# A change to a kernel

A Trainium2 kernel in raw Bass. Each change is traced through the code before it is run; then its result is given, and at the end why.

## The inputs

From the reference program:

~~~python
kernel_name = 'mk_flamingo_gated_d2_seqx_r8_9b69f9'
~~~

The reference program's inputs, by name, type and shape:

~~~text
x: float32 [32, 64, 128]
ctx_1024: float32 [32, 64, 128]
g_xattn: float32 [2]
g_ffn: float32 [2]
L0_xattn_Wq: float32 [128, 128]
L0_xattn_bq: float32 [128]
L0_xattn_Wk: float32 [128, 128]
L0_xattn_bk: float32 [128]
L0_xattn_Wv: float32 [128, 128]
L0_xattn_bv: float32 [128]
L0_xattn_Wo: float32 [128, 128]
L0_xattn_bo: float32 [128]
L0_ffn_Wr: float32 [128, 8]
L0_ffn_W1: float32 [8, 128, 512]
L0_ffn_b1: float32 [8, 512]
L0_ffn_W2: float32 [8, 512, 128]
L0_ffn_b2: float32 [8, 128]
L1_xattn_Wq: float32 [128, 128]
L1_xattn_bq: float32 [128]
L1_xattn_Wk: float32 [128, 128]
L1_xattn_bk: float32 [128]
L1_xattn_Wv: float32 [128, 128]
L1_xattn_bv: float32 [128]
L1_xattn_Wo: float32 [128, 128]
L1_xattn_bo: float32 [128]
L1_ffn_w_gate: float32 [352, 128]
L1_ffn_w_up: float32 [352, 128]
L1_ffn_w_down: float32 [128, 352]
~~~

## The kernel

This version passes the check below. Parts that the changes do not touch are left out, as marked.

~~~python
from contextlib import ExitStack
import numpy as np
import concourse.bass as bass
from concourse import mybir
F32 = mybir.dt.float32
I32 = mybir.dt.int32
ALU = mybir.AluOpType
ACT = mybir.ActivationFunctionType
AX = mybir.AxisListType.X
P = 128
B, S, D = 32, 64, 128
TILES = B * S // P
# ... lines 13 to 16 left out
MT = 3
# ... lines 18 to 20 left out
G4 = TILES // 4
PAIRS = TILES // 2
RPT = 2
MOE_TILES = (B * TOPK + E * (RPT - 1)) // RPT
SLOTS = RPT * MOE_TILES
# ... lines 26 to 30 left out
ROWS = B + SPARE
# ... lines 32 to 53 left out
class Steps:
# ... lines 55 to 58 left out
    def did(self, ins):
        ins.then_inc(self.sem, 1)
        self.n += 1
        return ins
# ... lines 63 to 69 left out
    def step(self, ins):
        self.did(ins)
        self.settle()
def build(nc, a):
    with ExitStack() as ctx:
        def sb(name, cols, dt=F32):
            return ctx.enter_context(nc.sbuf_tensor("s_" + name, [P] + list(cols), dt))
        x = sb("x", [TILES, D])
        xn = sb("xn", [TILES, D])
        xt = sb("xt", [ROWS * S])
        ctxS = sb("ctxT", [ROWS * S])
        ctxN = sb("ctxN", [TILES, D])
# ... lines 82 to 88 stand in the diff
                return v
            names = "abcdef"[:len(shape)]
            return v.rearrange(f"p ({' '.join(names)}) -> p {' '.join(names)}", **dict(zip(names, shape)))
        def carve(start, *shape):
            return shaped(region[:, start:start + int(np.prod(shape))], shape)
        taken = [0]
        def sm(*shape):
            lo = taken[0]
            taken[0] += int(np.prod(shape))
            return shaped(small[:, lo:taken[0]], shape)
        def pc(name, parts=P):
            lo, hi = COL[name]
            return par[0:parts, lo:hi]
# ... lines 102 to 104 left out
        acc = shaped(ctxS[:], (ROWS, S))
# ... lines 106 to 126 left out
        wguT, wdT = carve(24320, 2 * MT * P), carve(25088, MT, D)
# ... lines 128 to 136 left out
        y1 = carve(27904, 4, P)
# ... lines 138 to 140 left out
        hT = [carve(7040 + 2 * MT * P * i, 2, MT, P) for i in range(2)]
        stats, mv, ve, rstd = sm(TILES, 6), sm(TILES, 2), sm(TILES), sm(TILES)
        negmean, shift, spare = sm(TILES), sm(TILES), sm(1)
        tg, b64 = sm(4), sm(3, 8)
        mx = [sm(H) for _ in range(2)]
        pooled, lg, lmax, lidx, lidf = sm(B), sm(E), sm(8), sm(8).bitcast(mybir.dt.uint32), sm(2)
        ld, le, lw = sm(1), sm(1), sm(2)
        ls = sm(1)
        oh, mem, wt, wtT = sm(2, E), sm(E), sm(E), sm(B)
        tcol, tend, base2, rank = sm(NCOL), sm(MOE_TILES), sm(E), sm(E)
        slot_t, slot_k, ohs, ohb, ohw = sm(2, E), sm(2), sm(2, SLOTS), sm(SLOTS), sm(SLOTS)
# ... lines 152 to 170 stand in the diff
        xn_d xv_done xm_done xd_done xq_done xqt_done xqt_used gate_done gu_done sg_done hh_done hv_done hm_done hd_done hq_done ht_done ht_used dn_done x4_done out_done dve_d""".split()
        m = {n: ctx.enter_context(nc.semaphore(n)) for n in names}
        x_sem, ctx_sem = [m["ld_x0"], m["ld_x1"]], [m["ld_ctx0"], m["ld_ctx1"]]
        w_sem = [m[f"w{i}"] for i in range(6)]
# ... lines 175 to 184 stand in the diff
            dve.tensor_scalar(negmean[:, g0:g1], mv[:, g0:g1, 0], -1.0, None, ALU.mult).then_inc(m["ve_ready"], 1)
            dve.tensor_scalar(ve[:, g0:g1], mv[:, g0:g1, 1], EPS, None, ALU.add).then_inc(m["ve_ready"], 1)
        def normalise(eng, g0, g1, done, nth):
            eng.wait_ge(m["rstd_ready"], nth)
            for t in range(g0, g1):
                if eng is nc.scalar:
                    ins = eng.activation(xn[:, t, :], x[:, t, :], ACT.Identity, bias=shift[:, t:t + 1], scale=rstd[:, t:t + 1])
                else:
                    ins = eng.tensor_scalar(xn[:, t, :], x[:, t, :], rstd[:, t:t + 1], shift[:, t:t + 1], ALU.mult, ALU.add)
                ins.then_inc(done, 1)
        def powers(pool, g0, g1):
            ln["pool"] += 1
            pool.wait_ge(m["ve_ready"], 2 * ln["pool"])
            pool.tensor_tensor(rstd[:, g0:g1], ve[:, g0:g1], pc("half")[:, g0:g1], ALU.pow).then_inc(m["pow_done"], 1)
            pool.wait_ge(m["pow_done"], ln["pool"])
            pool.tensor_tensor(shift[:, g0:g1], negmean[:, g0:g1], rstd[:, g0:g1], ALU.mult).then_inc(m["rstd_ready"], 1)
# ... lines 201 to 219 left out
        def _(sp):
# ... lines 221 to 242 left out
            for q in range(PAIRS):
                sp.wait_ge(m["x4_done"], q + 1)
                sp.dma_start(out[q], x[:, 2 * q:2 * q + 2, :]).then_inc(m["out_done"], 16)
            sp.wait_ge(m["out_done"], 16 * PAIRS)
        @block.gpsimd
        def _(pool):
# ... lines 249 to 253 left out
            pool.memset(acc[:, B:ROWS, :], 0.0).then_inc(m["spare_zero"], 1)
            def bias_rows():
                pool.wait_ge(m["ld_rest"], 16)
                pool.tensor_copy(bvrep, pc("bv_col")[:, H:H + 1].broadcast_to([P, P])).then_inc(m["bias_rows"], 1)
                pool.tensor_copy(borow, pc("ident")[:, H:H + 1].broadcast_to([P, P])).then_inc(m["bias_rows"], 1)
            def head_blocks(g):
# ... lines 260 to 262 left out
                for j in range(8):
                    pool.tensor_scalar(kbd[g % 2][:, j, :], cols, hmask[:, j:j + 1], None, ALU.mult).then_inc(m["kbd_done"], 1)
            pool.wait_ge(m["hmask_ready"], 2)
            for r in range(2 * G4):
# ... lines 267 to 270 left out
                dst = (kT if r < G4 else qT)[:, 8 * (r % G4):8 * (r % G4) + 8, :]
                pool.tensor_tensor(dst, rt[r % 2][0], rt[r % 2][1], ALU.add).then_inc(m["rope_sum"], 1)
                if r == 3:
                    bias_rows()
            def bias_added(g):
                pool.wait_ge(m["xn_a_late" if g >= 2 else "xn_a"], 4 * (g % 2) + 4)
                pool.wait_ge(m["bias_ready"], 1)
                pool.tensor_tensor(x[:, 4 * g:4 * g + 4, :], x[:, 4 * g:4 * g + 4, :],
                                   bout.unsqueeze(1).broadcast_to([P, 4, D]), ALU.add).then_inc(m["x_biased"], 1)
# ... lines 280 to 289 left out
            pool.wait_ge(m["tr2_used"], G4)
# ... lines 291 to 302 left out
            pool.wait_ge(m["wsc_ready"], 1)
            pool.tensor_tensor(blocks(wv), blocks(wnat), spread(win, NB_W), ALU.mult).then_inc(m["wv_ready"], 1)
            gather(6, 7)
            pool.wait_ge(m["wabs_ready"], 1)
            pool.tensor_tensor(blocks(wm), blocks(wm), spread(win, NB_W), ALU.mult).then_inc(m["wm_ready"], 1)
            gather(7, 8)
            pool.wait_ge(m["wm_ready"], 1)
            pool.tensor_scalar(wm, wm, FINE, 1.5, ALU.mult, ALU.max).then_inc(m["wm_ready"], 1)
            gather(8, 10)
            pool.wait_ge(m["wv_ready"], 1)
            pool.wait_ge(m["wm_ready"], 2)
            pool.tensor_tensor(wd_, wm, wv, ALU.subtract).then_inc(m["wm_ready"], 1)
            gather(10, 11)
            pool.wait_ge(m["wm_ready"], 3)
            pool.tensor_tensor(wd_, wm, wd_, ALU.subtract).then_inc(m["wm_ready"], 1)
            gather(11, 12)
            pool.wait_ge(m["wm_ready"], 4)
            fp4_unscale(pool, wd_, wsc, NB_W, wv).then_inc(m["wq_ready"], 1)
# ... lines 321 to 326 stand in the diff
                pool.tensor_tensor(of1[:, 2 * q:2 * q + 2, :], of1[:, 2 * q:2 * q + 2, :], of2[:, 2 * q:2 * q + 2, :],
                                   ALU.add).then_inc(m["of_ready"], 1)
            def x_unscale(g):
                pool.wait_ge(m["xd_done"], g + 1)
                fp4_unscale(pool, qd[g % 2], xsc[g % 2], 4 * D // BLK, qv[g % 2]).then_inc(m["xq_done"], 1)
# ... lines 332 to 352 left out
        def _(act):
# ... lines 354 to 359 left out
            act.activation(tg, pc("gate"), ACT.Tanh).then_inc(m["gates"], 1)
            def values_kept(r):
                act.wait_ge(m["v_done"], r + 1)
                for half in range(2):
                    rows = slice(S * half, S * half + S)
                    src = ps[rows, 4 + r % 2, :].rearrange("p (b c h d) -> p b c h d", b=4, c=8, h=2)[:, :, :, half, :]
                    lo = (HD + 1) * half
                    act.copy(vbd[rows, 4 * r:4 * r + 4, :, lo:lo + HD], src).then_inc(m["v_used"], 1)
            def x_transposed(g):
                act.wait_ge(m["tr1"], g + 1)
                act.copy(xt[:, 512 * g:512 * g + 512], ps[:, 6 + g % 2, :]).then_inc(m["tr1_used"], 1)
# ... lines 371 to 377 left out
            def second_blocks(first):
# ... lines 379 to 381 left out
                for j in range(first, first + 4):
                    act.activation(kbd[1][:, j, :], cols, ACT.Identity, scale=hmask[:, j:j + 1]).then_inc(m["kbd_second"], 1)
# ... lines 384 to 391 left out
            def exponent(t):
                act.wait_ge(m["s_sub"], t + 1)
                act.activation(pr[t % 2], ssub[t % 2].rearrange("p h s -> p (h s)"), ACT.Exp, scale=scale).then_inc(m["exp_done"], 1)
# ... lines 395 to 399 left out
            def output_turned(t):
                act.wait_ge(m["at_done"], t + 1)
                act.copy(anT[t % 2], ps[:, 6 + t % 2, 2 * P:3 * P]).then_inc(m["at_copied"], 1)
            def context_turned(g):
                act.wait_ge(m["cf_done"], g + 1)
                act.copy(ctxF[:, 512 * g:512 * g + 512], ps[:, CTX_BANK[g], :]).then_inc(m["cf_used"], 1)
            def tokens_turned(g):
                act.wait_ge(m["tr2"], g + 1)
                act.copy(xt[:, 512 * g:512 * g + 512], ps[:, g, :]).then_inc(m["tr2_used"], 1)
            def kv_turned(n):
                act.wait_ge(m["kv_done"], n + 1)
                z, bank = (kf, 6 + n % 2) if n < G4 else (vf, 2 + n % 2)
                act.copy(z[:, 8 * (n % G4):8 * (n % G4) + 8].rearrange("p b c s -> p (b c s)"), ps[:, bank, :]).then_inc(m["kv_used"], 1)
# ... lines 413 to 436 left out
            act.copy(acc[:, 0:B, :], ps[:, 2, 0:B].unsqueeze(2).broadcast_to([P, B, S])).then_inc(m["acc_ready"], 1)
            kv_turned(1)
            def gelu(j):
                act.wait_ge(m["h_done"], j + 1)
                for c in range(FC):
                    ins = act.activation(hg[j % 3][:, c, :], ps[:, j % 3, RPT * S * c:RPT * S * (c + 1)], ACT.Gelu,
                                         bias=wbuf[j % 6][:, FF + FC * D + c:FF + FC * D + c + 1])
                ins.then_inc(m["hg_done"], 1)
            preload(ACT.Gelu)
            for j in range(MOE_TILES):
                gelu(j)
                if j == 6:
                    act.wait_ge(m["ld_ffn"], 16)
                    act.activation(wm, wnat, ACT.Abs).then_inc(m["wabs_ready"], 1)
            preload(ACT.Exp)
# ... lines 452 to 458 stand in the diff
            def heads_turned(k):
                act.wait_ge(m["hs_done"], k + 1)
                act.copy(cfs, ps[:, 4:6, 0:P]).then_inc(m["hs_read"], 1)
                act.wait_ge(m["hs_turned"], k + 1)
                act.copy(cfT.rearrange("p a b -> p (a b)"), ps[:, 6, 0:2 * P]).then_inc(m["cf_ready"], 1)
# ... lines 464 to 466 left out
            def turn_gx(k):
                act.wait_ge(m["lags_turned"], k + 1)
                if k:
                    act.wait_ge(m["g_done"], 4 * k)
                act.copy(gx, ps[:, 6, 0:P].rearrange("p (t h) -> p t h", h=H).unsqueeze(3).broadcast_to([P, TILES // 2, H, HD])
# ... lines 472 to 483 stand in the diff
            heads_turned(1)
            kv_turned(4)
            turn_gx(0)
# ... lines 487 to 497 left out
            def turned_x(g):
# ... lines 499 to 501 left out
                act.copy(xqT[g % 2], ps[:, 0, :]).then_inc(m["xqt_used"], 1)
# ... lines 503 to 505 left out
            def magnitude(q):
                act.wait_ge(m["hv_done"], q + 1)
                if q >= 2:
                    act.wait_ge(m["hd_done"], q - 1)
                act.activation(hm[q % 2], hh[q % 2].rearrange("p a n -> p (a n)"), ACT.Abs, scale=FINE).then_inc(m["hm_done"], 1)
            def x_magnitude(g):
                act.wait_ge(m["xv_done"], g + 1)
# ... lines 513 to 536 stand in the diff
                    turned_x(q // 2 + 1)
        @block.vector
        def _(dve):
            st = Steps(dve, m["dve_a"])
# ... lines 541 to 543 left out
            dve.tensor_reduce(hsum, pc("ident").rearrange("p (h d) -> p h d", d=HD), AX, ALU.add).then_inc(m["hmask_ready"], 1)
            dve.wait_ge(m["hmask_ready"], 1)
            dve.tensor_tensor(hmask, hsum[:, 0:8], hsum[:, 8:H], ALU.add).then_inc(m["hmask_ready"], 1)
            for r in range(2 * G4):
# ... lines 548 to 555 left out
                for j, table in enumerate(("cos", "sin")):
                    dve.scalar_tensor_tensor(
                        rt[r % 2][j], ps[:, 2 * (r % 2) + j, :].rearrange("p (b s) -> p b s", s=S), par[:, col + j:col + j + 1],
                        pc(table).unsqueeze(1).broadcast_to([P, 8, S]), ALU.add, ALU.mult).then_inc(m["rope_half"], 1)
                if r in (2, 5):
                    dve.wait_ge(m["rope_sum"], 1)
                    dve.wait_ge(m["hmask_ready"], 2)
                    for j in range(0 if r == 2 else 4, 4 if r == 2 else 8):
                        dve.tensor_scalar(kbd[0][:, j, :], kT[:, 0:8, :].rearrange("p b s -> p (b s)"), hmask[:, j:j + 1], None,
                                          ALU.mult).then_inc(m["kbd_first"], 1)
# ... lines 566 to 574 left out
            def subtract(t):
# ... lines 576 to 578 left out
                else:
                    dve.wait_ge(m["rope_sum"], 2 * G4 - 1 + t)
# ... lines 581 to 585 left out
            def divide(t):
                dve.wait_ge(m["rl_done"], t + 1)
                dve.tensor_tensor(an[t % 2].rearrange("p (h d) -> p h d", d=HD), values_out(t % 2)[:, :, 0:HD],
                                  rl[t % 2].unsqueeze(2).broadcast_to([P, H, HD]), ALU.mult).then_inc(m["an_done"], 1)
            def add_out(t):
                dve.wait_ge(m["y_done"], t + 1)
                dve.wait_ge(m["x_biased"], t // 4 + 1)
                dve.scalar_tensor_tensor(x[:, t, :], ps[:, 6 + t % 2, 3 * P:4 * P], tg[:, 0:1], x[:, t, :],
                                         ALU.mult, ALU.add).then_inc(m["x1_done"], 1)
# ... lines 595 to 598 left out
            dve.tensor_scalar(bout, ps[:, 4, 0:D], tg[:, 0:1], None, ALU.mult).then_inc(m["bias_ready"], 1)
            row_max(1)
            subtract(1)
            for t in range(TILES):
# ... lines 603 to 610 left out
                if t in (9, 13, 15):
                    g0, g1 = {9: (0, 8), 13: (8, 12), 15: (12, 15)}[t]
                    dve.wait_ge(m["x1_done"], g1)
                    ln_stats(dve, st, g0, g1)
                if t == 14:
                    normalise(dve, 8, 12, m["xn_b_late"], 4)
            add_out(TILES - 1)
# ... lines 618 to 623 stand in the diff
                dve.tensor_reduce(pooled[:, 8 * g:8 * g + 8], xt[:, 512 * g:512 * g + 512].rearrange("p (b s) -> p b s", s=S),
                                  AX, ALU.add).then_inc(m["pooled_ready"], 1)
            pool_group(0)
            normalise(dve, TILES - 1, TILES, m["xn_b_late"], 6)
# ... lines 628 to 631 left out
            sr.step(dve.tensor_scalar(lg[0:B], ps[0:B, 1, 0:E], 1.0 / S, None, ALU.mult))
# ... lines 633 to 638 left out
            dve.tensor_tensor(mem[0:B], oh[0:B, 0, :], oh[0:B, 1, :], ALU.add).then_inc(m["route_in"], 1)
# ... lines 640 to 643 left out
            dve.tensor_scalar(tcol[0:E], tcol[0:E], 1.5 * 2 ** 23, 1.5 * 2 ** 23, ALU.add, ALU.subtract).then_inc(m["route_in"], 1)
# ... lines 645 to 659 left out
            dve.tensor_tensor(ohb[0:B], ohs[0:B, 0, :], ohs[0:B, 1, :], ALU.add).then_inc(m["route_in"], 1)
# ... lines 661 to 672 left out
            dve.scalar_tensor_tensor(wt[0:B], oh[0:B, 1, :], lw[0:B, 1:2], wt[0:B], ALU.mult, ALU.add).then_inc(m["wt_ready"], 1)
            dve.scalar_tensor_tensor(ohw[0:B], ohs[0:B, 1, :], lw[0:B, 1:2], ohw[0:B], ALU.mult, ALU.add).then_inc(m["wt_ready"], 1)
# ... lines 675 to 677 left out
            dve.tensor_copy(wB, ps[:, 1, 0:SLOTS]).then_inc(m["weights_spread"], 1)
# ... lines 679 to 685 left out
            def collect(j, rows):
                dve.wait_ge(m["y2_done"], j + 1)
                if j:
                    dve.wait_ge(m["acc_done"], RPT * j)
                for k, b in enumerate(rows):
                    row = acc[:, bass.ds(b, 1), :].rearrange("p a s -> p (a s)")
                    w = wB[:, RPT * j + k:RPT * j + k + 1]
                    dve.scalar_tensor_tensor(row, ps[:, 4 + j % 2, S * k:S * k + S], w, row, ALU.mult, ALU.add).then_inc(m["acc_done"], 1)
            rows = rows_of(0)
            for i in range(CODES):
# ... lines 696 to 699 left out
                if i == 1:
                    dve.wait_ge(m["ld_ffn"], 16)
                    sr.did(dve.tensor_reduce(wmx, blocks(wnat), AX, ALU.max, apply_absolute_value=True))
                if i == 2:
                    sr.settle()
                    sr.step(dve.tensor_scalar(wsc, wmx, FINE / 6.0, FINE * 1e-12, ALU.mult, ALU.max))
                    sr.did(dve.reciprocal(win, wsc))
                if i == 3:
                    sr.settle()
                    dve.tensor_scalar(win, win, 1.0 - 2.0 ** -24, None, ALU.mult).then_inc(m["wsc_ready"], 1)
            dve.wait_ge(m["acc_done"], SLOTS)
            dc = Steps(dve, m["dve_c"])
            def group(z, g):
# ... lines 713 to 722 stand in the diff
                dve.wait_ge(m["kv_used"], g + 1)
                qps = ps[:, 2 * (g % 2) + 1, :].rearrange("p (b c s) -> p b c s", c=2, s=DFT)
                for z, k in ((pp, kf[:, rows]), (pq, kf[:, rows, ::-1, :])):
                    dve.tensor_tensor(z[:, rows], qps, k, ALU.mult).then_inc(m["pp_done"], 1)
            def best_lags(k):
# ... lines 728 to 730 left out
                for b in range(2):
                    dc.did(dve.max(v8[:, b, :], corr[:, b, :]))
                dc.settle()
# ... lines 734 to 739 left out
                dc.step(dve.scalar_tensor_tensor(sel, rest, -0.5 * FAR, ec, ALU.is_le, ALU.mult))
                dc.step(dve.tensor_reduce(s4, sel, AX, ALU.add))
                dc.step(dve.reciprocal(s4, s4))
                if k:
                    dve.wait_ge(m["lags_turned"], k)
                dve.tensor_tensor(gw, sel, s4.unsqueeze(2).broadcast_to([P, 2, S]), ALU.mult).then_inc(m["lags_ready"], 1)
            def roll_values(q):
                dve.wait_ge(m["kv_used"], G4 + q // 2 + 1)
                dve.wait_ge(m["g_done"], q + 1)
                rows = slice(4 * q, 4 * q + 4)
                for z, (o, v) in enumerate(((of1, vf[:, rows]), (of2, vf[:, rows, ::-1, :]))):
                    gps = ps[:, q % 2, :].rearrange("p (t z u c s) -> p z t u c s", t=2, z=2, u=2, c=2)[:, z]
# ... lines 752 to 757 stand in the diff
            for g in range(G4):
                moe_out(g)
            dve.tensor_scalar(bo1g, pc("bo1"), tg[:, 2:3], None, ALU.mult).then_inc(m["bo_scaled"], 1)
# ... lines 761 to 767 left out
            products(3)
            best_lags(0)
            best_lags(1)
# ... lines 771 to 783 stand in the diff
                if g >= 2:
                    dve.wait_ge(m["xqt_done"], g - 1)
                fp4_scale(dve, dd, xn[:, 4 * g:4 * g + 4, :].rearrange("p t d -> p (t d)"), 4 * D // BLK,
                          xmx[u], xsc[u], xin[u], qv[u]).then_inc(m["xv_done"], 1)
            def x_round(g):
                dve.wait_ge(m["xm_done"], g + 1)
                fp4_round(dve, dd, qv[g % 2], qm[g % 2], qd[g % 2]).then_inc(m["xd_done"], 1)
            def pair_step(q):
                u, w, n3 = q % 2, (q - 1) % 2, q % 3
                first, second = q < PAIRS, 1 <= q <= PAIRS
                if first:
                    dve.wait_ge(m["sg_done"], q + 1)
                    dve.wait_ge(m["gu_done"], q + 1)
                    dve.tensor_tensor(hh[u], sg[u], ps[:, 3:5, 0:MLP], ALU.mult).then_inc(m["hh_done"], 1)
                if second:
                    dve.wait_ge(m["hm_done"], q)
                    dd.step(fp4_off(dve, hd[w], hm[w], hh[w].rearrange("p a n -> p (a n)")))
                    fp4_off(dve, hd[w], hm[w], hd[w]).then_inc(m["hd_done"], 1)
                if first:
                    if q >= 3:
                        dve.wait_ge(m["hq_done"], q - 2)
# ... lines 805 to 824 stand in the diff
            out_and_stats(1)
            x_scale(0)
            roll_values(6)
            roll_values(7)
            x_round(0)
# ... lines 830 to 836 stand in the diff
                if q in (1, 3):
                    x_scale((q + 3) // 2)
        @block.tensor
        def _(pe):
            mm, tr = pe.matmul, pe.transpose
            ident = pc("ident")
            pe.wait_ge(m["ld_par"], 16)
            pe.wait_ge(m["ld_ctx0"], 16)
            def project(r):
                src = ctxT if r < G4 else shaped(xt[:, 0:B * S], (B, S))
                cols = src[:, 8 * (r % G4):8 * (r % G4) + 8, :].rearrange("p b s -> p (b s)")
# ... lines 848 to 851 left out
                mm(ps[:, 2 * (r % 2) + 1, :], pc(w[1]), cols, start=True, stop=True).then_inc(m["proj"], 1)
# ... lines 853 to 889 left out
            def keys_queries(t):
# ... lines 891 to 897 left out
                pe.wait_ge(m["rope_sum"], G4 + g + 1)
                if t >= 2:
                    pe.wait_ge(m["s_sub"], t - 1)
                else:
                    pe.wait_ge(m["rope_half"], 4 * G4 - 2 + 2 * t)
# ... lines 903 to 920 left out
            def weigh_values(t):
# ... lines 922 to 924 left out
                else:
                    pe.wait_ge(m["tr1_used"], G4)
# ... lines 927 to 932 left out
            def turn_output(t):
                pe.wait_ge(m["an_done"], t + 1)
                tr(ps[:, 6 + t % 2, 2 * P:3 * P], an[t % 2], ident).then_inc(m["at_done"], 1)
            def project_out(t):
                pe.wait_ge(m["at_copied"], t + 1)
                mm(ps[:, 6 + t % 2, 3 * P:4 * P], anT[t % 2], pc("wo_t"), start=True, stop=True).then_inc(m["y_done"], 1)
# ... lines 939 to 957 left out
            pe.wait_ge(m["v_used"], 4 * G4)
            pe.wait_ge(m["bias_rows"], 2)
            mm(ps[:, 4, 0:D], bvrep, pc("wo_t"), start=True, stop=False)
            mm(ps[:, 4, 0:D], borow, pc("wo0")[:, 0:D], start=False, stop=True).then_inc(m["bias_product"], 1)
# ... lines 962 to 992 left out
            def context_kv(n, first=0, last=4):
                bank = 6 + n % 2 if n < G4 else 2 + n % 2
                if first == 0:
                    pe.wait_ge(m["cf_used"], (2, 3, 3, G4)[n] if n < G4 else G4)
                    if 2 <= n < G4 or n >= G4 + 2:
                        pe.wait_ge(m["kv_used"], n - 1)
                    elif n == G4:
                        pe.wait_ge(m["xf_used"], G4)
                    elif n == G4 + 1:
                        pe.wait_ge(m["pp_done"], 2 * G4)
# ... lines 1003 to 1014 left out
            mm(ps[0:B, 1, 0:E], pooled, pc("wr"), start=True, stop=True).then_inc(m["route_mm"], 1)
# ... lines 1016 to 1020 left out
            mm(ps[0:B, 2, 0:E], pc("before_b", B), mem[0:B], start=True, stop=True).then_inc(m["route_mm"], 1)
# ... lines 1022 to 1024 left out
            mm(ps[0:B, 0, 0:E], tcol[0:E, 0:B], pc("before_e", E), start=True, stop=True).then_inc(m["route_mm"], 1)
            context_tiles(11, 12)
            pe.wait_ge(m["route_in"], 3)
            pe.wait_ge(m["tr2_used"], G4)
            mm(ps[0:1, 3, 0:MOE_TILES], pc("ones", E)[:, 0:1], tend[0:E], start=True, stop=True).then_inc(m["route_mm"], 1)
            context_tiles(12, 15)
            pe.wait_ge(m["route_in"], 4)
            mm(ps[0:1, 0, 0:SLOTS], pc("bcol", B), ohb[0:B], start=True, stop=True).then_inc(m["route_mm"], 1)
# ... lines 1033 to 1035 left out
            tr(ps[0:E, 3, P:P + B], wt[0:B], pc("ident", B)[:, 0:B]).then_inc(m["wt_turned"], 1)
            pe.wait_ge(m["wt_ready"], 2)
            mm(ps[:, 1, 0:SLOTS], pc("ones", B), ohw[0:B], start=True, stop=True).then_inc(m["wt_turned"], 1)
            context_kv(0, 2, 4)
            pe.wait_ge(m["wt_copied"], 1)
            mm(ps[:, 2, 0:B], pc("b2", E), wtT[0:E], start=True, stop=True).then_inc(m["b2_done"], 1)
            context_kv(1)
            def hidden(j):
                w = wbuf[j % 6]
                pe.wait_ge(w_sem[j % 6], 16 * (j // 6 + 1))
                pe.wait_ge(m["xg_done"], RPT * (j + 1))
# ... lines 1047 to 1053 left out
            def second(j):
                w = wbuf[j % 6]
                pe.wait_ge(m["hg_done"], j + 1)
                if j >= 2:
                    pe.wait_ge(m["acc_done"], RPT * (j - 1))
                elif j == 0:
                    pe.wait_ge(m["cf_used"], G4)
# ... lines 1061 to 1070 left out
            def turn_weights(g):
                pe.wait_ge(m["wq_ready"], 1)
                pe.wait_ge(*((m["wq_used"], 1) if g == 2 else (m["kv_used"], 7 + g)))
                for k in range(MT):
                    if g < 2:
                        ins = tr(ps[:, 2 + g % 2, P * k:P * k + P], wv[:, P * (MT * g + k):P * (MT * g + k) + P], ident)
                    else:
                        n = min(P, MLP - P * k)
# ... lines 1079 to 1090 stand in the diff
                    pe.wait_ge(m["xf_used"], g - 1)
                for k in range(4):
                    pe.wait_ge(*((m["xn_c_late"], k + 1) if g == 3 else (m["xn_c"], 4 * g + k + 1)))
                    ins = mm(ps[:, 2 * (g % 2), P * k:P * k + P], xn[:, 4 * g + k, :], pc("dft"), start=True, stop=True)
                ins.then_inc(m["xf_done"], 1)
            def queries(g):
# ... lines 1097 to 1099 left out
                mm(ps[:, 2 * (g % 2) + 1, :], pc("wq1"), xf[:, 512 * g:512 * g + 512], start=True, stop=False)
                frequency_bias(2 * (g % 2) + 1, 0).then_inc(m["q_done"], 1)
            def sum_heads(g):
                pe.wait_ge(m["pp_done"], 2 * g + 2)
                if g == 0:
                    pe.wait_ge(m["x2_done"], G4)
# ... lines 1106 to 1116 left out
            def correlate(h):
                pe.wait_ge(m["hs_read"], h + 1)
                pe.wait_ge(m["kv_used"], G4)
                for n in range(2):
                    ins = tr(ps[:, 6, P * n:P * n + P], cfs[:, n, :], ident)
                ins.then_inc(m["hs_turned"], 1)
                pe.wait_ge(m["cf_ready"], h + 1)
                if h:
                    pe.wait_ge(m["corr_read"], h)
                for n, w in enumerate(("idft_p", "idft_r")):
# ... lines 1127 to 1137 stand in the diff
            queries(1)
            to_frequency(2)
            sum_heads(0)
            queries(2)
# ... lines 1142 to 1149 left out
            def turn_lags(h):
                pe.wait_ge(m["lags_ready"], h + 1)
                if h:
                    pe.wait_ge(m["gx_ready"], h)
                tr(ps[:, 6, 0:P], gw.rearrange("p b s -> p (b s)"), ident).then_inc(m["lags_turned"], 1)
            def spectrum(q):
                pe.wait_ge(m["gx_ready"], q // 4 + 1)
                if q >= 2:
                    pe.wait_ge(m["of_done"], 2 * (q - 1))
                for k in range(2):
                    ins = mm(ps[:, q % 2, 2 * P * k:2 * P * k + 2 * P], gx[:, (2 * q + k) % 8].rearrange("p h d -> p (h d)"),
                             pc("dft_g"), start=True, stop=True)
                ins.then_inc(m["g_done"], 1)
            def out_product(g):
                pe.wait_ge(m["of_ready"], 2 * g + 2)
                for k in range(4):
# ... lines 1166 to 1175 stand in the diff
            spectrum(1)
            turn_lags(1)
            spectrum(2)
            context_kv(6)
# ... lines 1180 to 1204 left out
            def gate_up(q):
                pe.wait_ge(m["xqt_used"], q // 2 + 1)
                pe.wait_ge(*((m["sg_done"], q) if q else (m["of_done"], 2 * PAIRS)))
                pe.wait_ge(m["wq_used"], 3)
                for n in range(2):
                    if n:
                        pe.wait_ge(*((m["hh_done"], q) if q else (m["y1_ready"], G4)))
                    for t in range(2):
                        lo = P * (2 * (q % 2) + t)
                        ins = mm(ps[:, 1 + 2 * n + t, 0:MLP], xqT[(q // 2) % 2][:, lo:lo + P], wguT[:, MT * P * n:MT * P * n + MLP],
                                 start=True, stop=True)
                    ins.then_inc(m["gu_done" if n else "gate_done"], 1)
            def turn_h(q):
                pe.wait_ge(m["hq_done"], q + 1)
                if q:
# ... lines 1220 to 1225 stand in the diff
                        ins = tr(ps[0:n, 5 + t, P * k:P * k + P], hq[q % 2][:, t, P * k:P * k + n], ident)
                ins.then_inc(m["ht_done"], 1)
            def down(q):
# ... lines 1229 to 1238 stand in the diff
            gate_up(0)
            for q in range(PAIRS + 2):
                if q + 1 < PAIRS:
# ... lines 1242 to 1244 left out
                if 1 <= q <= PAIRS:
# ... lines 1246 to 1248 left out
                if PAIRS - 2 <= q <= PAIRS:
                    keep_clock(9 if q == PAIRS - 2 else 3, 0)
                if q in (0, 2, 4):
                    turn_x(q // 2 + 1)
def _constants():
# ... lines 1254 to 1290 left out
    g1 = np.concatenate([cos, cos])
    g1[DFT] = alt
# ... lines 1293 to 1352 left out
~~~

## The check

Each version is built for the chip and then run in the instruction-level simulator with its race detector on. The run must end, and the outputs must be finite and agree with the reference within bounds. A version can fail by a data race, a semaphore race, a deadlock, NaN or inf, wrong values, a read of memory that it has not written, or a refusal by the build. The simulator fills memory that was never written with NaN and refuses most reads of bytes that still belong to an earlier tile. The race detector takes semaphore waits and drains, with what follows from them, as order. Queue order serves between TensorE's matmuls and transposes, except in the row-tile case below; on another engine it does not order a compute instruction's write after an earlier compute instruction's read, whatever the distance. It also counts as data races, when nothing orders them, two engines on one PSUM bank and 32-partition quadrant, reads included; two matmuls from different row tiles of one tiling mode into one bank and quadrant; and two Pool instructions in which different Q7 cores both read or both write the same 16 partitions, the cores being counted from each operand's start partition. A wait on an engine's compute instruction covers its earlier compute instructions. Most reads of SBUF or PSUM bytes last written under another tensor's name are refused, padding included.

## Change 1, to the kernel above

~~~diff
--- before.py
+++ after.py
@@ -82,7 +82,7 @@
         par = sb("par", [NPAR])
         wall = sb("wall", [E, WEXP])
         region = sb("region", [28480])
-        small = sb("small", [2136])
+        small = sb("small", [2264])
         ps = ctx.enter_context(nc.psum_tensor("ps", [P, 8, 512], F32))
         def shaped(v, shape):
             if len(shape) == 1:
@@ -152,19 +152,20 @@
         pk, pk1, packed, experts = sm(SLOTS), sm(CODES), sm(CODES).bitcast(I32), sm(MOE_TILES).bitcast(I32)
         v8, s4 = sm(2, 8), sm(2)
         bo1g = sm(D)
+        identg = sm(P)
         wmx, wsc, win = sm(NB_W), sm(NB_W), sm(NB_W)
         xmx, xsc, xin = ([sm(4 * D // BLK) for _ in range(2)] for _ in range(3))
         NH = MLP // BLK
         hsc, hin = ([sm(2 * NH) for _ in range(3)] for _ in range(2))
         hmx = [sm(2 * NH, 2)[:, :, 0] for _ in range(3)]
-        assert taken[0] <= 2136, taken[0]
+        assert taken[0] <= 2264, taken[0]
         names = """ld_par ld_x0 ld_x1 ld_ctx0 ld_ctx1 ld_rest ld_ctxn ld_wall ld_ffn kbd_first kbd_second kbd_done spare_zero vbd_zero vbd_half hmask_ready bias_rows bias_product bias_ready x_biased gates preloaded
         ve_ready pow_done rstd_ready xn_a xn_a_late dve_a proj rope_half rope_sum v_done v_used tr1 tr1_used
         s_done mx_done s_sub exp_done tp_done pt_done pv_done rl_done an_done at_done at_copied y_done x1_done
         xn_b xn_b_late tr2 tr2_used pool_sums pooled_ready route_mm route_in dve_r ld_ready le_ready experts_ready packed_ready weights_spread wt_ready wt_turned wt_copied b2_done acc_ready
         cf_done cf_used kv_done kv_used bias64_ready
         w0 w1 w2 w3 w4 w5 xg_done h_done hg_done y2_done acc_done
-        wsc_ready wabs_ready wv_ready wm_ready wq_ready wq_tr wq_used bo_scaled bo_added
+        wsc_ready wabs_ready wv_ready wm_ready wq_ready wq_tr wq_used bo_scaled bo_added ident_scaled x2_read x3_read
         x2_tr x2_done xn_c xn_c_late xf_done xf_used q_done pp_done hs_done hs_read hs_turned cf_ready corr_done corr_read
         dve_c lead_ready lead_exp lags_ready lags_turned gx_ready g_done of_done of_ready
         y1_done y1_ready o_done x3_done
@@ -175,10 +176,12 @@
         block = ctx.enter_context(nc.Block())
         scale = float(HD) ** -0.5
         ln = {"pool": 0}
-        def ln_stats(dve, st, g0, g1):
+        def ln_stats(dve, st, g0, g1, src=None, read=None):
             for t in range(g0, g1):
-                st.did(dve.bn_stats(stats[:, t, :], x[:, t, :]))
+                st.did(dve.bn_stats(stats[:, t, :], x[:, t, :] if src is None else src[:, P * (t - g0):P * (t - g0) + P]))
             st.settle()
+            if read is not None:
+                read()
             for t in range(g0, g1):
                 st.did(dve.bn_aggr(mv[:, t, :], stats[:, t, :]))
             st.settle()
@@ -321,6 +324,7 @@
             gather(12, CODES)
             for g in range(G4):
                 powers(pool, 4 * g, 4 * g + 4)
+            pool.wait_ge(m["x2_done"], G4)
             normalise(pool, 12, 16, m["xn_c_late"], 10)
             def values_added(q):
                 pool.wait_ge(m["of_done"], 2 * q + 2)
@@ -452,7 +456,15 @@
             def weights_turned(g):
                 act.wait_ge(m["wq_tr"], g + 1)
                 dst = wdT.rearrange("p c d -> p (c d)") if g == 2 else wguT[:, MT * P * g:MT * P * (g + 1)]
-                act.copy(dst, ps[:, 2 + g % 2, 0:MT * P]).then_inc(m["wq_used"], 1)
+                src = ps[:, 2 + g % 2, 0:MT * P]
+                ins = act.activation(dst, src, ACT.Identity, scale=tg[:, 3:4]) if g == 2 else act.copy(dst, src)
+                ins.then_inc(m["wq_used"], 1)
+            def experts_added(g):
+                act.wait_ge(m["x2_tr"], g + 1)
+                act.copy(x[:, 4 * g:4 * g + 4, :].rearrange("p t d -> p (t d)"), ps[:, 4 + g % 2, :]).then_inc(m["x2_done"], 1)
+            def attention_added(g):
+                act.wait_ge(m["o_done"], g + 1)
+                act.copy(x[:, 4 * g:4 * g + 4, :].rearrange("p t d -> p (t d)"), ps[:, 5 + g % 2, :]).then_inc(m["x3_done"], 1)
             def x_turned(g):
                 act.wait_ge(m["xf_done"], g + 1)
                 act.copy(xf[:, 512 * g:512 * g + 512], ps[:, 2 * (g % 2), :]).then_inc(m["xf_used"], 1)
@@ -472,12 +484,19 @@
                          ).then_inc(m["gx_ready"], 1)
             def y1_turned(g):
                 act.wait_ge(m["y1_done"], g + 1)
-                act.copy(y1.rearrange("p a b -> p (a b)"), ps[:, 4, :]).then_inc(m["y1_ready"], 1)
+                act.activation(y1.rearrange("p a b -> p (a b)"), ps[:, 4, :], ACT.Identity, scale=tg[:, 2:3]).then_inc(m["y1_ready"], 1)
             kv_turned(2)
+            experts_added(0)
             kv_turned(3)
-            for g in range(3):
-                normalise(act, 4 * g, 4 * g + 4, m["xn_c"], 7 + g)
-                x_turned(g)
+            experts_added(1)
+            normalise(act, 0, 4, m["xn_c"], 7)
+            experts_added(2)
+            x_turned(0)
+            experts_added(3)
+            normalise(act, 4, 8, m["xn_c"], 8)
+            x_turned(1)
+            normalise(act, 8, 12, m["xn_c"], 9)
+            x_turned(2)
             x_turned(3)
             heads_turned(0)
             exp_lead(0)
@@ -513,24 +532,33 @@
                 if g >= 2:
                     act.wait_ge(m["xd_done"], g - 1)
                 act.activation(qm[g % 2], qv[g % 2], ACT.Abs, scale=FINE).then_inc(m["xm_done"], 1)
+            attention_added(0)
             normalise(act, 0, 4, m["xn_d"], 11)
             y1_turned(2)
+            attention_added(1)
             normalise(act, 4, 8, m["xn_d"], 12)
             x_magnitude(0)
             y1_turned(3)
+            attention_added(2)
+            attention_added(3)
             turned_x(0)
             normalise(act, 8, 12, m["xn_d"], 13)
             silu(0)
             x_magnitude(1)
             normalise(act, 12, 16, m["xn_d"], 14)
-            for q in range(PAIRS + 1):
+            def finish(q):
+                act.wait_ge(m["dn_done"], q + 1)
+                act.copy(x[:, 2 * q:2 * q + 2, :].rearrange("p t d -> p (t d)"), ps[:, 7, 0:2 * D]).then_inc(m["x4_done"], 1)
+            for q in range(PAIRS + 2):
                 if q + 1 < PAIRS:
                     silu(q + 1)
                 if q < PAIRS:
                     magnitude(q)
                 if q in (1, 3):
                     x_magnitude((q + 3) // 2)
-                if q >= 1:
+                if q >= 2:
+                    finish(q - 2)
+                if 1 <= q <= PAIRS:
                     act.wait_ge(m["ht_done"], q)
                     act.copy(hT[(q - 1) % 2].rearrange("p a k b -> p a (k b)"), ps[:, 5:7, 0:MT * P]).then_inc(m["ht_used"], 1)
                 if q in (0, 2, 4):
@@ -618,6 +646,7 @@
             dve.wait_ge(m["x1_done"], TILES)
             ln_stats(dve, st, TILES - 1, TILES)
             sr = Steps(dve, m["dve_r"])
+            dve.tensor_scalar(identg, pc("ident"), tg[:, 1:2], None, ALU.mult).then_inc(m["ident_scaled"], 1)
             dve.tensor_scalar(b64, pc("bias1").unsqueeze(2).broadcast_to([P, 3, 8]), float(S), None, ALU.mult).then_inc(m["bias64_ready"], 1)
             def pool_group(g):
                 dve.wait_ge(m["tr2_used"], g + 1)
@@ -713,10 +742,7 @@
                 return z[:, 4 * g:4 * g + 4, :].rearrange("p t d -> p (t d)")
             def moe_out(g):
                 dve.wait_ge(m["x2_tr"], g + 1)
-                dve.scalar_tensor_tensor(group(x, g), ps[:, 4 + g % 2, :], tg[:, 1:2], group(x, g),
-                                         ALU.mult, ALU.add).then_inc(m["x2_done"], 1)
-                dve.wait_ge(m["x2_done"], g + 1)
-                ln_stats(dve, dc, 4 * g, 4 * g + 4)
+                ln_stats(dve, dc, 4 * g, 4 * g + 4, ps[:, 4 + g % 2, :])
             def products(g):
                 rows = slice(8 * g, 8 * g + 8)
                 dve.wait_ge(m["q_done"], g + 1)
@@ -752,6 +778,7 @@
                     dve.tensor_tensor(o[:, 2 * q:2 * q + 2, :], gps, v, ALU.mult).then_inc(m["of_done"], 1)
             def bias_added(g):
                 dve.wait_ge(m["bo_scaled"], 1)
+                dve.wait_ge(m["x2_done"], g + 1)
                 dve.wait_ge(*((m["xn_c_late"], 4) if g == 3 else (m["xn_c"], 4 * g + 4)))
                 dve.tensor_tensor(x[:, 4 * g:4 * g + 4, :], x[:, 4 * g:4 * g + 4, :],
                                   bo1g.unsqueeze(1).broadcast_to([P, 4, D]), ALU.add).then_inc(m["bo_added"], 1)
@@ -771,13 +798,9 @@
             for q in range(4):
                 roll_values(q)
             dd = Steps(dve, m["dve_d"])
-            def attention_out(g):
-                dve.wait_ge(m["bo_added"], g + 1)
+            def out_and_stats(g):
                 dve.wait_ge(m["o_done"], g + 1)
-                dve.scalar_tensor_tensor(group(x, g), ps[:, 5, :], tg[:, 2:3], group(x, g), ALU.mult, ALU.add).then_inc(m["x3_done"], 1)
-            def x_stats(g):
-                dve.wait_ge(m["x3_done"], g + 1)
-                ln_stats(dve, dd, 4 * g, 4 * g + 4)
+                ln_stats(dve, dd, 4 * g, 4 * g + 4, ps[:, 5 + g % 2, :])
             def x_scale(g):
                 u = g % 2
                 dve.wait_ge(m["xn_d"], 4 * g + 4)
@@ -805,20 +828,11 @@
                     dve.wait_ge(m["hh_done"], q + 1)
                     flat = hh[u].rearrange("p a n -> p (a n)")
                     k = dd.mark(dve.tensor_reduce(hmx[n3], blocks(flat), AX, ALU.max, apply_absolute_value=True))
-                if q >= 3:
-                    finish(q - 3)
                 if first:
                     dd.after(k)
                     dd.step(dve.tensor_scalar(hsc[n3], hmx[n3], FINE / 6.0, FINE * 1e-12, ALU.mult, ALU.max))
                     dd.step(dve.reciprocal(hin[n3], hsc[n3]))
                     fp4_shrunk(dve, blocks(flat), blocks(flat), spread(hin[n3], 2 * NH)).then_inc(m["hv_done"], 1)
-            def finish(q):
-                dve.wait_ge(m["dn_done"], q + 1)
-                both = x[:, 2 * q:2 * q + 2, :].rearrange("p t d -> p (t d)")
-                dve.scalar_tensor_tensor(both, ps[:, 7, 0:2 * D], tg[:, 3:4], both, ALU.mult, ALU.add).then_inc(m["x4_done"], 1)
-            def out_and_stats(g):
-                attention_out(g)
-                x_stats(g)
             out_and_stats(0)
             roll_values(4)
             roll_values(5)
@@ -830,7 +844,7 @@
             out_and_stats(2)
             out_and_stats(3)
             x_scale(1)
-            for q in range(PAIRS + 3):
+            for q in range(PAIRS + 1):
                 pair_step(q)
                 if q in (0, 2, 4):
                     x_round(q // 2 + 1)
@@ -1079,12 +1093,17 @@
                         lo = 2 * MT * P + P * k
                         ins = tr(ps[0:n, 2, P * k:P * k + P], wv[:, lo:lo + n], ident)
                 ins.then_inc(m["wq_tr"], 1)
-            def turn_experts(g):
+            def add_experts(g):
+                if g < 2:
+                    pe.wait_ge(m["acc_done"], SLOTS - RPT * (1 - g))
+                else:
+                    pe.wait_ge(m["x2_done"], g - 1)
+                    pe.wait_ge(m["ve_ready"], 2 * (g + 5))
+                mm(ps[:, 4 + g % 2, :], ident, x[:, 4 * g:4 * g + 4, :].rearrange("p t d -> p (t d)"), start=True, stop=False)
                 pe.wait_ge(m["acc_done"], SLOTS)
-                if g >= 2:
-                    pe.wait_ge(m["x2_done"], g - 1)
                 for k in range(4):
-                    ins = tr(ps[:, 4 + g % 2, P * k:P * k + P], acc[:, 8 * g + 2 * k:8 * g + 2 * k + 2, :].rearrange("p b s -> p (b s)"), ident)
+                    ins = mm(ps[:, 4 + g % 2, P * k:P * k + P], acc[:, 8 * g + 2 * k:8 * g + 2 * k + 2, :].rearrange("p b s -> p (b s)"), identg,
+                             start=False, stop=(k == 3))
                 ins.then_inc(m["x2_tr"], 1)
             def to_frequency(g):
                 if g >= 2:
@@ -1127,11 +1146,11 @@
                     ins = mm(ps[:, 7, 0:P], cfT[:, n, :], pc(w), start=(n == 0), stop=(n == 1))
                 ins.then_inc(m["corr_done"], 1)
             context_kv(2)
-            turn_experts(0)
-            turn_experts(1)
+            add_experts(0)
+            add_experts(1)
             context_kv(3)
-            turn_experts(2)
-            turn_experts(3)
+            add_experts(2)
+            add_experts(3)
             to_frequency(0)
             queries(0)
             to_frequency(1)
@@ -1166,10 +1185,16 @@
                     ins = mm(ps[:, 4, P * k:P * k + P], of1[:, 4 * g + k, :], pc("wo1"), start=True, stop=True)
                 ins.then_inc(m["y1_done"], 1)
             def out_tokens(g):
+                pe.wait_ge(m["bo_added"], g + 1)
+                if g == 0:
+                    pe.wait_ge(m["gx_ready"], 2)
+                if g >= 2:
+                    pe.wait_ge(m["x3_done"], g - 1)
+                    pe.wait_ge(m["ve_ready"], 2 * (g + 9))
+                bank = 5 + g % 2
+                mm(ps[:, bank, :], ident, x[:, 4 * g:4 * g + 4, :].rearrange("p t d -> p (t d)"), start=True, stop=False)
                 pe.wait_ge(m["y1_ready"], g + 1)
-                if g:
-                    pe.wait_ge(m["x3_done"], g)
-                mm(ps[:, 5, :], pc("idft_o"), y1.rearrange("p a b -> p (a b)"), start=True, stop=True).then_inc(m["o_done"], 1)
+                mm(ps[:, bank, :], pc("idft_o"), y1.rearrange("p a b -> p (a b)"), start=False, stop=True).then_inc(m["o_done"], 1)
             turn_lags(0)
             spectrum(0)
             context_kv(5)
@@ -1220,6 +1245,7 @@
                     pe.wait_ge(m["ht_used"], q)
                 else:
                     pe.wait_ge(m["x3_done"], G4)
+                    pe.wait_ge(m["ve_ready"], 2 * (G4 + 10))
                 for t in range(2):
                     for k in range(MT):
                         n = min(P, MLP - P * k)
@@ -1229,10 +1255,12 @@
                 pe.wait_ge(m["ht_used"], q + 1)
                 if q:
                     pe.wait_ge(m["x4_done"], q)
+                mm(ps[:, 7, 0:2 * D], ident, x[:, 2 * q:2 * q + 2, :].rearrange("p t d -> p (t d)"), start=True, stop=False)
                 for t in range(2):
                     for k in range(MT):
                         n = min(P, MLP - P * k)
-                        ins = mm(ps[:, 7, D * t:D * t + D], hT[q % 2][0:n, t, k, :], wdT[0:n, k, :], start=(k == 0), stop=(k == MT - 1))
+                        ins = mm(ps[:, 7, D * t:D * t + D], hT[q % 2][0:n, t, k, :], wdT[0:n, k, :],
+                             start=False, stop=(t == 1 and k == MT - 1))
                 ins.then_inc(m["dn_done"], 1)
             turn_x(0)
             keep_clock(2, 7)
~~~

### Trace

1. The diff, hunk by hunk.
- `small` grows from 2136 to 2264 columns; `identg = sm(P)` takes 128; the assert follows. New semaphores are `ident_scaled`, `x2_read`, `x3_read`.
- `ln_stats` gains `src` and `read`; with `src`, `bn_stats` reads 128-column pieces of it.
- Pool waits `x2_done` >= G4 before `normalise(pool, 12, 16, ...)`.
- ACT: `weights_turned` scales group 2 by `tg[:, 3:4]`. New `experts_added` (PSUM banks 4/5 to `x`, `x2_done`) and `attention_added` (banks 5/6 to `x`, `x3_done`). `y1_turned` scales by `tg[:, 2:3]`. The call order changes, and `finish` (bank 7) moves to ACT with `x4_done`.
- DVE: writes `identg`. `moe_out` becomes statistics read from bank 4 + g%2, `out_and_stats` the same from bank 5 + g%2. `bias_added` gains an `x2_done` wait. `finish` leaves, and the loop shrinks to PAIRS+1.
- PE: `add_experts`, `out_tokens` and `down` seed the bank with `ident` times `x`, then accumulate. `turn_h` gains a `ve_ready` wait.

2. Space. TILES = 32·64/128 = 16, G4 = 4, PAIRS = 8. `identg` needs 128 columns and both constants rise by 128, so the carve still fits. The growth is 512 bytes per partition. The total cannot be formed because NPAR and others are left out; nothing printed suggests an overflow.

3. `identg`: who writes it before it is read? DVE issues `dve.tensor_scalar(identg, pc("ident"), tg[:, 1:2], ...)` before pooling. `ident_scaled` is never waited on. PE reads it after `pe.wait_ge(m["acc_done"], SLOTS)`, and `acc_done` comes from later DVE instructions in `collect`. The check says that a wait on an engine's compute instruction covers its earlier compute instructions, so this closes.

4. `add_experts` arithmetic. For g=0 the seed `mm(ps[:, 4, :], ident, x[0:4])` with `start=True` writes all 512 columns, so every column's bit is set. The four following matmuls use `start=False` on 128 columns each and add acc.T · diag(tg1). The Trainium skill's PSUM page says that a matmul without first_mm adds where the bit is set, so the sum is x + tg1·acc.T. The values hold.

5. Is the seed for g=0 safe against DVE's `collect`, which reads bank 4 + j%2? It waits `acc_done` >= SLOTS − RPT = SLOTS − 2, so all tiles but the last are collected. That frees bank 4 if the last tile uses bank 5, which needs MOE_TILES even. TOPK and E are in lines left out, so parity is not settled here. For g=1 the wait is SLOTS, which covers bank 5.

6. Reuse of banks for g=2: PE waits `x2_done` >= 1 and `ve_ready` >= 2·7 = 14. The nth arguments of `normalise` number the statistics groups: xn_c uses 7, 8, 9 and xn_c_late uses 10, so group 7 is `moe_out(0)`, whose second `ve_ready` increment makes 14. For g=3 it is 16, after `moe_out(1)`. PE therefore waits separately for two readers of each bank, ACT and DVE. Likewise `out_tokens(2)` waits 2·11 = 22 and `turn_h(0)` waits 2·14 = 28. The counts agree.

7. Are those two readers ordered with each other? On ACT:
`act.wait_ge(m["x2_tr"], g + 1)`
`act.copy(x[:, 4 * g:4 * g + 4, :]..., ps[:, 4 + g % 2, :]).then_inc(m["x2_done"], 1)`
On DVE:
`dve.wait_ge(m["x2_tr"], g + 1)`
`ln_stats(dve, dc, 4 * g, 4 * g + 4, ps[:, 4 + g % 2, :])`
For g=0 both start when `x2_tr` reaches 1. ACT reads bank 4 on all 128 partitions; DVE runs four `bn_stats` on columns 0..511 of the same bank and partitions. No `x2_done` wait stands in `moe_out`, and no wait on `dve_c`, `ve_ready` or `x2_read` stands in `experts_added`.

8. Could an earlier or surrounding wait supply that order? ACT runs `kv_turned(2)`, which waits only `kv_done` >= 3, then `experts_added(0)`. PE's `context_kv(2)` comes before `add_experts(0)`, so that cannot depend on statistics from `x2_tr` = 1. On DVE, `for g in range(G4): moe_out(g)` contains nothing else. In `ln_stats` the hook `if read is not None: read()` is the place for a signal after the reads, but neither `moe_out` nor `out_and_stats` passes `read`, and `x2_read` and `x3_read` are never incremented or awaited in the printed lines. The pair stays unordered.

9. Does a read against a read count? The check counts two engines on one PSUM bank and quadrant, reads included. The Trainium skill's PSUM page agrees for the chip: ScalarE-read with VectorE-read on one bank × quadrant raised the collision error. Here all four quadrants overlap. For g=1 the same pair stands on bank 5, for g=2 on bank 4 and for g=3 on bank 5.

10. The attention stage repeats the shape. `attention_added(g)` and `out_and_stats(g)` both wait `o_done` >= g+1 and both read bank 5 + g%2. At g=0 it is bank 5, at g=1 bank 6, at g=3 bank 6. Nothing printed orders them either.

11. Deadlock. PE's `add_experts(2)` needs `x2_done` >= 1 and `ve_ready` >= 14, both downstream only of `x2_tr` = 1. ACT's `normalise(act, 0, 4, "xn_c", 7)` needs `rstd_ready` >= 7, from Pool after `ve_ready` 14. ACT reaches it after `experts_added(0)` and `experts_added(1)`, which give the `x2_done` counts that PE's `add_experts(2)` and `add_experts(3)` ask of it. In the last loop, `finish(q-2)` at q=2 waits `dn_done` >= 1; `down(0)` needs `ht_used` >= 1, given at ACT's iteration q=1. At q=9 `finish(7)` waits `dn_done` >= 8, after `ht_used` 8 at q=8. No cycle shows.

12. Writers of `x`. ACT's copy follows PE's read through `x2_tr`. `bias_added` on DVE waits `x2_done` >= g+1, and `out_tokens` waits `bo_added`. Pool's `normalise(pool, 12, 16)` now waits `x2_done` >= 4. `down` reads `x` after `ht_used`, from ACT instructions after the `attention_added` calls. These close.

13. Weighing. The seeds, scales and semaphore counts hold. Bank 4's last collection rests on an unseen parity. What remains is certain in the printed code: ACT and DVE read the same PSUM bank after the same `x2_tr` wait with no order between them, first at g=0. The forecast is a data race in the form of a PSUM bank conflict between `experts_added(0)` and the `bn_stats` of `moe_out(0)`, with the `o_done` pair behind it.

Verdict before the run: it fails with a data race (chance of passing: 4 in 100).

### Result

The version failed with a data race.

~~~text
PsumBankConflict: PSUM bank conflict (core 0): Activation READ(ps) and the earlier DVE READ(ps) both use PSUM bank 4, partitions 0-31, and nothing orders them: the earlier instruction is DVE instruction #318 and engine Activation is only synchronized with DVE instructions through #314.
Prior Instruction I-3793 : DVE BNStats out=[dt.float32@s_small_set+18:[[2264, 128], [1, 6]]] in=[dt.float32@ps_set+2432:[[4096, 128], [1, 128]]]  update:S[dve_c]++1
Current Instruction I-2207 : ACT TensorCopy wait:S[x2_tr]>=1 out=[dt.float32@s_x_set:[[2048, 128], [1, 512]]] in=[dt.float32@ps_set+2048:[[4096, 128], [1, 512]]]  update:S[x2_done]++1
~~~

## Trying a fix

Steps 7 to 10 found it: DVE #318, the fourth `BNStats`, and the ACT copy share bank 4; ACT is synchronized only through #314. ACT needs each group's `ve_ready` count in both stages. That leaves its `x` copy unordered before its own `normalise`, so it also waits for `x2_done`/`x3_done`.

~~~diff
--- before.py
+++ after.py
@@ -462,8 +462,12 @@
             def experts_added(g):
                 act.wait_ge(m["x2_tr"], g + 1)
+                act.wait_ge(m["ve_ready"], 2 * (g + 7))
                 act.copy(x[:, 4 * g:4 * g + 4, :].rearrange("p t d -> p (t d)"), ps[:, 4 + g % 2, :]).then_inc(m["x2_done"], 1)
+                act.wait_ge(m["x2_done"], g + 1)
             def attention_added(g):
                 act.wait_ge(m["o_done"], g + 1)
+                act.wait_ge(m["ve_ready"], 2 * (g + 11))
                 act.copy(x[:, 4 * g:4 * g + 4, :].rearrange("p t d -> p (t d)"), ps[:, 5 + g % 2, :]).then_inc(m["x3_done"], 1)
+                act.wait_ge(m["x3_done"], g + 1)
             def x_turned(g):
                 act.wait_ge(m["xf_done"], g + 1)
~~~

`st.settle()` puts the `bn_stats` reads before both `ve_ready` increments, so 14 to 20 and 22 to 28 order each ACT copy after its statistics. DVE needs no copy of the same group for them, so no cycle shows. The completion waits order `x` before `normalise` on ACT. Left-out ACT and PE calls, and a conflict hidden behind the first one, remain the risk; the printed chains otherwise close. Chance of passing: 80 in 100.

The patched version passed the check.

The pass confirms that both pairs of readers, on `x2_tr` and on `o_done`, are ordered; the patched version was not run on a chip. The patch cures the fault and keeps the seeds, the ACT copies and the statistics from PSUM. It gives up the overlap of the two readers. No run tested the completion waits alone; those that follow `experts_added(3)` and `attention_added(2)` order more than the next ACT lines need.

## Why change 1 failed

The deciding rule is the check's: two engines on one PSUM bank and quadrant race, reads included, and a shared wait on PE orders neither reader with the other. Before the change DVE alone read the results of these two stages from PSUM, and its statistics came from `x`.

A chip would be exposed as well (not run): the Trainium skill's PSUM page reports ScalarE-read with VectorE-read on one bank and quadrant raising `PSUM_COLLISION` on 20 of 20 executes, with colliding readers mostly getting wrong data.

The trace in hindsight. The forecast was right. Step 7 decided it, by setting the two `x2_tr` waits side by side; step 8 ruled out an earlier order and step 9 gave the rule that reads count. Step 12 leaves out readers of `x` on ACT itself. One is `normalise(act, 0, 4, m["xn_c"], 7)`, whose `rstd_ready` wait in the failing version descends from `x2_tr` and not from `x2_done`. The attention stage has the same gap in `normalise(act, 0, 4, m["xn_d"], 11)`, `normalise(act, 4, 8, m["xn_d"], 12)` and `normalise(act, 8, 12, m["xn_d"], 13)`: in the printed lines their `rstd_ready` waits descend from `o_done` and not from the `x3_done` of the copy that wrote the same tiles. No message speaks of these reads, and the patched version waits for `x2_done` or `x3_done` before each. Recounted, 2·7 = 14, 2·8 = 16, 2·11 = 22 and 2·14 = 28 in step 6, and `finish(7)` at q=9 in step 11, all hold.

Step 5 left the parity of MOE_TILES open because lines are left out; the patched version keeps that seed wait, so the simulator accepts it. The same pass supports steps 3 and 4, and the last loop of step 11, in the simulator only. It does not test the `ve_ready` waits of step 6 by themselves: in the patched version `x2_done` and `x3_done` come after the same `ve_ready` counts, so they already imply them. The `o_done` pair of step 10 was not reported in the failing run; the patched version orders it too.

To carry over. When a change lets a second engine read a PSUM bank and 32-partition quadrant that one engine used to drain, check that a wait orders the two readers with each other; a shared wait on the producer orders neither, and reads against reads count.
